# A change to a kernel

A Trainium2 kernel in raw Bass. Each change is traced through the code before it is run; then its result is given, and at the end why.

## The kernel

This version passes the check below. Parts that the changes do not touch are left out, as marked.

~~~python
import concourse.bass as bass
from concourse import mybir
from contextlib import ExitStack
F32 = mybir.dt.float32
I32 = mybir.dt.int32
ONE_HOT = mybir.dt.uint8
ALU = mybir.AluOpType
ACT = mybir.ActivationFunctionType
AX = mybir.AxisListType
P = 128
B, N, D = 8, 2048, 128
RT = N // P
BD = B * D
HEADS, HD = 8, 16
FFN = 2 * D
FC = FFN // P
CMAX = 11
CREST = 10
EMAX = CMAX * P
BLK = 64
# ... lines 21 to 27 stand in the diff
EPS = 1e-5
KINDS = ("gat", "tf", "tf", "gat")
class Chain:
    def __init__(self, eng, sem):
        self.eng, self.sem, self.base, self.n = eng, sem, 0, 0
    def link(self, ins):
        ins.then_inc(self.sem, 1)
        self.n += 1
        self.eng.wait_ge(self.sem, self.base + self.n)
    def loop(self, i, per):
        self.start, self.per = self.base + self.n, per
        self.base, self.n = self.start + i * per, 0
    def end(self, turns):
        assert self.n == self.per, (self.n, self.per)
        self.base, self.n = self.start + turns * self.per, 0
class Semaphores:
    def __init__(self, nc):
        self.nc, self.made = nc, {}
    def get(self, name):
        if name not in self.made:
            self.made[name] = self.nc.alloc_semaphore(name)
        return self.made[name]
    def renew(self):
        if self.made:
            self.nc.clear_and_free_semaphores(list(self.made.values()))
            self.nc.all_engine_barrier()
        self.made = {}
def hold(eng, sem, value):
    eng.wait_ge(sem, value)
    eng.nop(nofuse=True)
def first_edge_tile(t):
    return 0 if isinstance(t, int) and t == 0 else CMAX + CREST * (t - 1)
def edge_tiles(t):
    return CMAX if isinstance(t, int) and t == 0 else CREST
def build(nc, a, out, layers=4):
    ctx = ExitStack()
    with ctx:
        def sb(name, shape, dt=F32):
            return ctx.enter_context(nc.sbuf_tensor(name, shape, dt))
        def ps(name, shape):
            return ctx.enter_context(nc.psum_tensor(name, shape, F32))
        sems = Semaphores(nc)
        sem = sems.get
        xs = nc.dram_tensor("xs", (RT, P, BD), F32).ap()
        ao = nc.dram_tensor("ao", (RT, P, BD), F32).ap()
        qq = nc.dram_tensor("qq", (RT, P, BD), F32).ap()
        si = nc.dram_tensor("si", (RT, P, B), F32).ap()
        kk = nc.dram_tensor("kk", (N, BD), F32).ap()
        vv = nc.dram_tensor("vv", (N, BD), F32).ap()
        sj = nc.dram_tensor("sj", (N, B), F32).ap()
        starts = nc.dram_tensor("starts", (RT, EMAX + P), F32).ap()
        ident = sb("ident", [P, P])
        ones = sb("ones", [P, P])
        below = sb("below", [P, P])
        lane = sb("lane", [P, P])
        edge_id = sb("edge_id", [P, CMAX])
        tile_start = sb("tile_start", [P, CMAX])
        capacity = sb("capacity", [P, RT])
        fits = sb("fits", [P, 1], I32)
        neighbour = sb("neighbour", [P, RT, CMAX], I32)
        local_row = sb("local_row", [P, RT, CMAX])
        row_from = sb("row_from", [P, RT, CMAX])
        row_to = sb("row_to", [P, RT, CMAX])
        spread_bits = sb("spread_bits", [P, RT, CMAX, P], ONE_HOT)
        select_bits = sb("select_bits", [P, RT, CMAX, P], ONE_HOT)
        w = {}
        for L, kind in enumerate(KINDS):
            if kind == "tf":
                w[L] = dict(qkv=sb(f"wqkv{L}", [P, 3 * D]), wo=sb(f"wo{L}", [P, D]), w1=sb(f"w1{L}", [P, FFN]),
# ... lines 97 to 101 left out
        arena = sb("arena", [P, ARENA])
        def carve(*shapes):
# ... lines 104 to 115 left out
            assert at <= ARENA, at
            return views
        bank = [ps(f"bank{i}", [P, 4 * P]) if i in (6, 7) else None for i in range(8)]
        pair = [ps(f"pair{i}", [P, 8 * P]) for i in range(3)]
        bank[0], bank[1] = pair[0][:, 0:512], pair[0][:, 512:1024]
        bank[2], bank[3] = pair[1][:, 0:512], pair[1][:, 512:1024]
        bank[4], bank[5] = pair[2][:, 0:512], pair[2][:, 512:1024]
# ... lines 123 to 131 left out
        nz, adj_rows, block_sum, cum, keep32, table, deg, before, total, over = carve(
            (N,), (2, N), (RT, NBLK), (RT * NBLK,), (RT * NBLK,), (RT, TABW), (RT,), (RT,), (RT,), (RT,))
        adj_rows = adj_rows.bitcast(I32)
        with nc.Block() as block:
# ... lines 136 to 140 left out
            def _(sp):
                def load(t, slot):
                    for src, lo, hi in zip(tile_rows(adj_by_row, t), (0, 1), (1, P)):
                        sp.dma_start(adj_rows[lo:hi, slot:slot + 1, :], src.rearrange("r q n -> q r n")
# ... lines 145 to 147 left out
                with sp.Fori(1, RT // 2) as i:
# ... lines 149 to 152 left out
            def _(act):
                n = 0
                for L, kind in enumerate(KINDS):
# ... lines 156 to 165 left out
                    else:
                        loads = [(w[L]["w"][:, 0:D], a[pre + "W"])]
# ... lines 168 to 201 left out
            def _(v):
# ... lines 203 to 212 left out
                with v.Fori(1, RT // 2) as i:
# ... lines 214 to 251 left out
        with nc.Block() as block:
# ... lines 253 to 258 left out
            def _(act):
                with act.Fori(0, RT) as t:
# ... lines 261 to 265 left out
            def _(g):
# ... lines 267 to 271 left out
                with g.Fori(0, RT // 2) as i:
# ... lines 273 to 279 left out
            def _(pe):
                def step(t):
# ... lines 282 to 289 left out
                    for k in range(3):
                        lo, hi = k * 512, min((k + 1) * 512, EMAX)
                        mm = pe.matmul(bank[1 + k][0:1, 0:hi - lo], ones[:, 0:1], nz[:, lo:hi], start=True, stop=True)
                    mm.then_inc(start_ready, 1)
                step(0)
                with pe.Fori(1, RT) as t:
                    step(t)
            @block.sync
            def _(sp):
                for slot in range(2):
                    sp.sem_inc(start_out[slot], 16)
                with sp.Fori(0, RT // 2) as i:
# ... lines 302 to 307 left out
            def _(v):
# ... lines 309 to 311 left out
                def find_block(t, slot, half):
# ... lines 313 to 345 left out
                    v.wait_ge(start_out[slot], 16 * half + 16)
                    for k in range(3):
                        lo, hi = k * 512, min((k + 1) * 512, EMAX)
                        ins = v.tensor_scalar(start_row[0:1, slot, lo:hi], bank[1 + k][0:1, 0:hi - lo], 1.0, -BIG,
                                              ALU.min, ALU.mult)
                    ins.then_inc(sem("start_made"), 1)
                def find_column(t, slot, half):
                    v.wait_ge(blk_in[slot], 16 * CMAX * (half + 1))
# ... lines 354 to 362 left out
                with v.Fori(0, RT // 2 - 1) as i:
# ... lines 364 to 374 left out
        def given_rows(t):
            return [(src.rearrange("r q b d -> (r q) b d"), lo, hi) for src, lo, hi in zip(tile_rows(x_by_row, t), (0, 1), (1, P))]
        def result_rows(t):
            return [(dst.rearrange("r q b d -> (r q) b d"), lo, hi) for dst, lo, hi in zip(tile_rows(out_by_row, t), (0, 1), (1, P))]
        for L in range(layers):
# ... lines 380 to 382 left out
            project(nc, sem, carve, bank, pair, w[L], KINDS[L], L, ident, tile_rows, x_rows, qq, kk_by_row, vv_by_row, si, sj_by_row)
            sems.renew()
            attend(nc, sem, carve, bank, pair, KINDS[L], L, neighbour, spread_bits, select_bits, ident,
# ... lines 386 to 390 left out
def project(nc, sem, carve, bank, pair, w, kind, L, ident, tile_rows, x_rows, qq, kk_by_row, vv_by_row, si, sj_by_row):
    tf = kind == "tf"
    x_tile, x_turned, stage, small, w_turned = carve((2, BD), (2, 4 * D), (2, 3, BD), (2, 2 * B), (D,))
# ... lines 394 to 400 left out
    with nc.Block() as block:
        @block.sync
        def _(sp):
            def load(t, slot):
                for src, lo, hi in x_rows(t):
                    dst = x_tile[lo:hi, slot, :]
                    sp.dma_start(dst if len(src.shape) == 2 else dst.rearrange("p (b d) -> p b d", b=B), src).then_inc(x_in[slot], 16)
            def store(t, slot):
                sp.wait_ge(evac_v, (4 if tf else 1) * (t + 1))
                sp.wait_ge(evac_a, (4 if tf else 1) * (t + 1))
                if tf:
                    sp.dma_start(qq[bass.ds(t, 1)].rearrange("r q n -> q r n"), stage[:, slot, 0:1, :]).then_inc(out_sem[slot], 16)
                    pieces = [(kk_by_row, stage[:, slot, 1, :]), (vv_by_row, stage[:, slot, 2, :])]
                else:
                    sp.wait_ge(small_v, t + 1)
                    sp.dma_start(si[bass.ds(t, 1)].rearrange("r q n -> q r n"), small[:, slot:slot + 1, 0:B]).then_inc(out_sem[slot], 16)
                    pieces = [(vv_by_row, stage[:, slot, 2, :]), (sj_by_row, small[:, slot, B:2 * B])]
                for view, src in pieces:
                    for dst, lo, hi in zip(tile_rows(view, t), (0, 1), (1, P)):
                        sp.dma_start(dst.rearrange("r q n -> (r q) n"), src[lo:hi]).then_inc(out_sem[slot], 16)
            load(0, 0)
            load(1, 1)
            with sp.Fori(0, RT // 2 - 1) as i:
                for slot in range(2):
                    sp.wait_ge(turned, 2 * (2 * i + slot) + 2)
                    load(2 * i + slot + 2, slot)
                    store(2 * i + slot, slot)
            store(RT - 2, 0)
            store(RT - 1, 1)
# ... lines 430 to 432 left out
        def _(pe):
# ... lines 434 to 438 left out
            def turn(n, k, turn_no):
                slot, half = (k // 2) % 2, k % 2
# ... lines 441 to 444 left out
                for b in range(4):
                    at = (4 * half + b) * D
                    tr = pe.transpose(bank[half][:, b * P:(b + 1) * P], x_tile[:, slot, at:at + D], ident[:])
                tr.then_inc(turned, 1)
            def multiply(n, k):
                half = k % 2
                pe.wait_ge(x_copied, n + 1)
                for b in range(4):
                    lhs = x_turned[:, half, b * P:(b + 1) * P]
                    if tf:
                        if not (isinstance(n, int) and n == 0):
                            pe.wait_ge(evac_a if b % 2 else evac_v, 2 * n - 1 + b // 2)
                        pe.matmul(bank[2 + b][:, 0:3 * D], lhs, w["qkv"][:], start=True, stop=True).then_inc(product, 1)
                    else:
                        if b == 0 and not (isinstance(n, int) and n < 2):
                            pe.wait_ge(evac_a if half else evac_v, n // 2 if isinstance(n, int) else n_half[0])
                        pe.matmul(bank[2 + half][:, b * D:(b + 1) * D], lhs, w["w"][:, 0:D], start=True, stop=True)
                        if b == 0 and half == 0 and not (isinstance(n, int) and n < 4):
                            pe.wait_ge(small_v, (n // 2 if isinstance(n, int) else n_half[0]) - 1)
                        col = 2 * (4 * half + b)
                        mm = pe.matmul(bank[4 + (k // 2) % 2][:, col:col + 2], lhs, w["w"][:, D:D + 2], start=True, stop=True)
# ... lines 466 to 473 left out
            with pe.Fori(1, RT // 2 - 1) as i:
# ... lines 475 to 483 left out
        def evacuate(eng, copy, n, k, done, uses, first):
            slot, half = (k // 2) % 2, k % 2
            mine = 1 if eng is nc.scalar else 0
            if tf:
                for b in (mine, mine + 2):
                    eng.wait_ge(product, 4 * n + b + 1)
                    if not first and half == 0 and b < 2:
                        eng.wait_ge(out_sem[slot], 16 * stores * uses)
                    at = (4 * half + b) * D
                    copy(stage[:, slot, :, at:at + D], bank[2 + b][:, 0:3 * D].rearrange("p (m d) -> p m d", m=3)).then_inc(done, 1)
            elif half == mine:
                eng.wait_ge(product, n + 1)
                if not first:
                    eng.wait_ge(out_sem[slot], 16 * stores * uses)
                copy(stage[:, slot, 2, half * 4 * D:(half + 1) * 4 * D], bank[2 + half]).then_inc(done, 1)
        @block.scalar
        def _(act):
# ... lines 501 to 514 left out
            with act.Fori(1, RT // 2 - 1) as i:
# ... lines 516 to 524 left out
        def _(v):
            def turn(n, k, t, uses, first):
                evacuate(v, v.tensor_copy, n, k, evac_v, uses, first)
                if not tf and k % 2 == 1:
                    slot = (k // 2) % 2
                    v.wait_ge(product, n + 1)
                    v.tensor_copy(small[:, slot, :].rearrange("p (m b) -> p b m", m=2),
                                  bank[4 + slot][:, 0:2 * B].rearrange("p (b m) -> p b m", m=2)).then_inc(small_v, 1)
            for k in range(4):
                turn(k, k, k // 2, 0, True)
            with v.Fori(1, RT // 2) as i:
                for k in range(4):
                    turn(4 * i + k, k, 2 * i + k // 2, i, False)
def attend(nc, sem, carve, bank, pair, kind, L, neighbour, spread_bits, select_bits, ident,
           starts, qq, kk, vv, si, sj, ao, fits, ones, adj_by_row, tile_rows):
    by_edge = attend_by_edge(nc, sem, carve, bank, pair, kind, L, neighbour, spread_bits, select_bits, ident,
                             starts, qq, kk, vv, si, sj, ao)
    dense = attend_dense(nc, sem, carve, bank, pair, kind, L, ident, qq, kk, vv, si, sj, ao, ones, adj_by_row, tile_rows)
    def either(eng, edge_program, dense_program):
        fit = eng.value_load(fits[0:1, 0:1], min_val=0, max_val=1)
        with eng.If(fit == 1):
            edge_program(eng)
        with eng.Else():
            dense_program(eng)
# ... lines 549 to 564 left out
def attend_dense(nc, sem, carve, bank, pair, kind, L, ident, qq, kk, vv, si, sj, ao, ones, adj_by_row, tile_rows):
    tf = kind == "tf"
    H = HEADS if tf else 1
    W = D // H
    SCALE = float(HD) ** -0.5 if tf else 1.0
    KT = N // P
    (keys, values, keys_turned, masked, probs, probs_turned, bias, adj_rows, q_tile, q_heads, o_stage, head_mask, top,
     shift, den, q_pair, k_pair) = carve((KT, D), (KT, D), (N,), (N,), (N,), (N,), (N,), (N,), (D,), (HEADS, P), (D,),
# ... lines 573 to 578 left out
    raised, p_tr, p_copied, summed = new("d_exp"), new("d_p_tr"), new("d_p_copied"), new("d_summed")
    den_step, o_made, o_out = new("d_den"), new("d_o"), new("d_o_out")
    loads = 3 if tf else 3
    def tiles(eng, per_tile, per_batch):
        with eng.Fori(0, RT) as t:
            per_tile(t)
            with eng.Fori(0, B) as b:
                per_batch(t, b, B * t + b)
    nothing = lambda t: None
# ... lines 588 to 599 left out
    def sync(sp):
        sp.wait_ge(made, 2)
        def per_tile(t):
            sp.wait_ge(o_made, H * B * t + 1)
            for src, lo, hi in zip(tile_rows(adj_by_row, t), (0, 1), (1, P)):
                sp.dma_start(adj_rows[lo:hi, :], src.rearrange("r q n -> (r q) n")).then_inc(adj_in, 16)
        def per_batch(t, b, m):
# ... lines 607 to 610 left out
            if tf:
                sp.dma_start(keys, by_tile(kk)[:, :, cols]).then_inc(kv_in, 16)
                sp.dma_start(q_tile, qq[bass.ds(t, 1), :, cols].rearrange("r q n -> (r q) n")).then_inc(kv_in, 16)
# ... lines 614 to 619 left out
            sp.dma_start(ao[bass.ds(t, 1), :, cols].rearrange("r q n -> (r q) n"), o_stage).then_inc(o_out, 16)
        tiles(sp, per_tile, per_batch)
        sp.wait_ge(o_out, 16 * RT * B + 16)
    def tensor(pe):
        def per_batch(t, b, m):
            hold(pe, kv_in, 16 * loads * (m + 1))
            if tf:
# ... lines 627 to 630 left out
                pe.transpose(bank[5][:, 0:P], q_tile, ident[:]).then_inc(q_tr, 1)
            for h in range(H):
# ... lines 633 to 649 left out
                for k in range(KT):
                    mm = pe.matmul(bank[4][:, 0:W], probs_turned[:, k * P:(k + 1) * P], values[:, k, h * W:(h + 1) * W],
                                   start=(k == 0), stop=(k == KT - 1))
                mm.then_inc(summed, 1)
        tiles(pe, nothing, per_batch)
    def scalar(act):
        def per_batch(t, b, m):
            if tf:
                act.wait_ge(k_tr, m + 1)
                for k in range(2):
                    act.copy(keys_turned[:, k * 1024:(k + 1) * 1024], pair[k][:]).then_inc(k_copied, 1)
            for h in range(H):
                n = H * m + h
                if not tf:
                    act.wait_ge(scored, n + 1)
                    for k in range(2):
                        act.copy(masked[:, k * 1024:(k + 1) * 1024], pair[k][:]).then_inc(read, 1)
                act.wait_ge(shifted, n + 1)
                act.wait_ge(o_made, n + 1)
                act.activation(probs, masked, ACT.Exp, bias=shift, scale=SCALE, accum_out=den).then_inc(raised, 1)
                act.wait_ge(p_tr, n + 1)
                for k in range(2):
                    act.copy(probs_turned[:, k * 1024:(k + 1) * 1024], pair[k][:]).then_inc(p_copied, 1)
        tiles(act, nothing, per_batch)
    def vector(v):
        v.wait_ge(made, 2)
        def per_tile(t):
            v.wait_ge(adj_in, 32 * t + 32)
            v.wait_ge(o_made, H * B * t + 1)
            v.tensor_scalar(bias, adj_rows, 0, -BIG, ALU.is_equal, ALU.mult).then_inc(bias_made, 1)
            hold(v, bias_made, t + 1)
        def per_batch(t, b, m):
            if tf:
                v.wait_ge(q_tr, m + 1)
                v.tensor_tensor(q_heads, bank[5][:, 0:P].rearrange("p (a q) -> p a q", a=1).broadcast_to([P, HEADS, P]),
                                head_mask.rearrange("p (h a) -> p h a", a=1).broadcast_to([P, HEADS, P]), ALU.mult
                                ).then_inc(q_masked, 1)
            for h in range(H):
                n = H * m + h
                if tf:
                    v.wait_ge(scored, n + 1)
                    v.wait_ge(raised, n + 1)
                    for k in range(2):
                        cols = slice(k * 1024, (k + 1) * 1024)
                        v.tensor_tensor(masked[:, cols], pair[k][:], bias[:, cols], ALU.add).then_inc(biased, 1)
                    v.wait_ge(biased, 2 * n + 2)
                else:
                    v.wait_ge(read, 2 * n + 2)
                    v.scalar_tensor_tensor(masked, masked, SLOPE, masked, ALU.mult, ALU.max).then_inc(biased, 1)
                    v.wait_ge(biased, 2 * n + 1)
                    v.tensor_tensor(masked, masked, bias, ALU.add).then_inc(biased, 1)
                    v.wait_ge(biased, 2 * n + 2)
                v.tensor_reduce(top, masked, AX.X, ALU.max).then_inc(topped, 1)
                v.wait_ge(topped, n + 1)
                v.tensor_scalar(shift, top, -BIG / 2, -SCALE, ALU.max, ALU.mult).then_inc(shifted, 1)
                v.wait_ge(raised, n + 2)
                v.tensor_scalar(den, den, TINY, None, ALU.max).then_inc(den_step, 1)
                v.wait_ge(den_step, 2 * n + 1)
                v.reciprocal(den, den).then_inc(den_step, 1)
                v.wait_ge(den_step, 2 * n + 2)
                v.wait_ge(summed, n + 1)
                if h == 0:
                    v.wait_ge(o_out, 16 * m + 16)
                v.tensor_scalar(o_stage[:, h * W:(h + 1) * W], bank[4][:, 0:W], den, None, ALU.mult).then_inc(o_made, 1)
        tiles(v, per_tile, per_batch)
    return gpsimd, sync, tensor, scalar, vector
def attend_by_edge(nc, sem, carve, bank, pair, kind, L, neighbour, spread_bits, select_bits, ident,
                   starts, qq, kk, vv, si, sj, ao):
    tf = kind == "tf"
    G = B * HEADS if tf else B
# ... lines 720 to 729 stand in the diff
    q_in = [new("q_in0_"), new("q_in1_")]
    k_landed = [new(f"k_landed{r}_") for r in range(K_RING)]
    v_landed = [new(f"v_landed{r}_") for r in range(V_RING)]
    sj_in = [new("sj_in0_"), new("sj_in1_")]
    start_in, idx_k_made, idx_v_made = new("start_in"), new("idx_k_made"), new("idx_v_made")
    spread_made, spread_q, prod_made, score_made = new("spread_made"), new("spread_q"), new("prod_made"), new("score_made")
    raw_made = new("raw_made")
    tp_full, tp_read = new("tp_full"), new("tp_read")
    scan_fwd, scan_back, shifted, prob_ready = new("scan_fwd"), new("scan_back"), new("shifted"), new("prob_ready")
    select_made, weighted, summed = new("select_made"), new("weighted"), new("summed")
    den_step, o_ready, o_out = new("den_step"), new("o_ready"), [new("o_out0_"), new("o_out1_")]
# ... lines 741 to 746 stand in the diff
        return CHUNK if zero(t) else CREST // 2
    def slot_of(t, c, ring):
        if zero(t):
# ... lines 750 to 761 stand in the diff
    def turn_of_probs(t, m):
        return 5 * t + 4 + m
    def width(t):
        return max(edge_tiles(t) if has(t) else 0, edge_tiles(t - 2) if has(t, 2) else 0)
    def gpsimd(g):
        def step(t, par, half):
            where = lambda idx, c: bass.IndirectOffsetOnAxis(ap=idx[:, par, c:c + 1], axis=0)
            if has(t):
                if has(t, 2):
                    if tf:
                        hold(g, prod_made, g0(t - 1))
                    else:
                        hold(g, raw_made, t - 1)
                g.tensor_copy(idx_k[:, par:par + 1, :], neighbour[:, bass.ds(t, 1), :]).then_inc(idx_k_made, 1)
                hold(g, idx_k_made, t + 1)
            if has(t, 2):
                if has(t, 4):
                    hold(g, weighted, g0(t - 3))
                g.tensor_copy(idx_v[:, par:par + 1, :], neighbour[:, bass.ds(t - 2, 1), :]).then_inc(idx_v_made, 1)
                hold(g, idx_v_made, t - 1)
            for c in range(width(t)):
                if has(t) and c < edge_tiles(t):
                    if tf:
                        slot, _ = slot_of(t, c, K_RING)
                        if not (zero(t) and c < K_RING):
                            hold(g, prod_made, g0(t) + c - K_RING + 1)
                        g.indirect_dma_start(out=k_ring[:, slot, :], out_offset=None, in_=kk, in_offset=where(idx_k, c)
                                             ).then_inc(k_landed[slot], 16)
                    else:
                        g.indirect_dma_start(out=sj_edge[:, par, c, :], out_offset=None, in_=sj, in_offset=where(idx_k, c)
                                             ).then_inc(sj_in[par], 16)
                if has(t, 2) and c < edge_tiles(t - 2):
                    u = t - 2
                    slot, _ = slot_of(u, c, V_RING)
                    if not (zero(u) and c < V_RING):
                        hold(g, weighted, g0(u) + c - V_RING + 1)
                    g.indirect_dma_start(out=v_ring[:, slot, :], out_offset=None, in_=vv, in_offset=where(idx_v, c)
                                         ).then_inc(v_landed[slot], 16)
        steps(g, step)
    def sync(sp):
        def load_q(t, par):
            dst, src = (q_tile[:, par, :], qq) if tf else (q_tile[:, par, 0:B], si)
            sp.dma_start(dst, src[bass.ds(t, 1)].rearrange("r q n -> (r q) n")).then_inc(q_in[par], 16)
        def store(t, par):
            sp.wait_ge(o_ready, t + 1)
            sp.dma_start(ao[bass.ds(t, 1)].rearrange("r q n -> (r q) n"), o_stage[:, par, :]).then_inc(o_out[par], 16)
        def step(t, par, half):
            if has(t, -1):
# ... lines 810 to 817 stand in the diff
                sp.dma_start(row_start[0:G, :], starts[bass.ds(t, 1), :].broadcast_to([G, EMAX + P])).then_inc(start_in, 16)
        load_q(0, 0)
        steps(sp, step)
        store(RT - 1, 1)
        for s in range(2):
            sp.wait_ge(o_out[s], 16 * (RT // 2))
    def tensor(pe):
        def turn_scores(t, k):
            lo, hi = k * GROUP_S, min((k + 1) * GROUP_S, edge_tiles(t))
            pe.wait_ge(score_made, g0(t) + hi if tf else t + 1)
            if not (zero(t) and k == 0):
                hold(pe, tp_read, turn_of_scores(t, k) - 1)
            for c in range(lo, hi):
                tr = pe.transpose(bank[6][0:G, (c - lo) * P:(c - lo + 1) * P], score[:, c, :], ident[:])
            tr.then_inc(tp_full, 1)
        def turn_probs(t, m):
            lo, hi = m * GROUP_P, min((m + 1) * GROUP_P, edge_tiles(t))
            pe.wait_ge(prob_ready, t + 1)
            hold(pe, tp_read, turn_of_probs(t, m) - 1)
            for c in range(lo, hi):
                tr = pe.transpose(bank[6][:, (c - lo) * G:(c - lo + 1) * G], turned[0:G, c * P:(c + 1) * P], ident[0:G, 0:G])
            tr.then_inc(tp_full, 1)
        def spread_queries(t, c, par, half):
            h = int(c >= cut(t))
            if c == 0:
                pe.wait_ge(q_in[par], 16 * half + 16)
            if c in (0, cut(t)):
                pe.wait_ge(spread_made, 2 * t + h + 1)
            lhs = spread[:, h, c - h * cut(t), :]
            if tf:
                slot = slot_of(t, c, 2)[0]
                if not (zero(t) and c < 2):
                    pe.wait_ge(prod_made, g0(t) + c - 1)
                for k in range(2):
                    mm = pe.matmul(pair[slot][:, k * 512:(k + 1) * 512], lhs, q_tile[:, par, k * 512:(k + 1) * 512],
                                   start=True, stop=True)
                mm.then_inc(spread_q, 1)
# ... lines 855 to 874 stand in the diff
                for c in range(min(ahead, edge_tiles(t))):
                    spread_queries(t, c, par, half)
            if tf and has(t, 1):
                turn_scores(t - 1, 2)
            for c in range(CMAX):
                if has(t, 2) and c < edge_tiles(t - 2):
                    sum_values(t - 2, c, par)
                if has(t) and c + ahead < edge_tiles(t):
                    spread_queries(t, c + ahead, par, half)
                if has(t, 1) and c in (3, 4):
# ... lines 885 to 893 stand in the diff
            lo, hi = k * GROUP_S, min((k + 1) * GROUP_S, edge_tiles(t))
            act.wait_ge(tp_full, turn_of_scores(t, k))
            act.copy(turned[0:G, lo * P:hi * P], bank[6][0:G, 0:(hi - lo) * P]).then_inc(tp_read, 1)
        def widen(t, h, bits, wide, used, made):
            if not zero(t):
                act.wait_ge(used, g0(t - 1) + (edge_tiles(t - 1) if h else cut(t - 1)))
            lo, hi = (cut(t), edge_tiles(t)) if h else (0, cut(t))
            act.copy(wide[:, h:h + 1, 0:hi - lo, :], bits[:, bass.ds(t, 1), lo:hi, :]).then_inc(made, 1)
        def step(t, par, half):
            if tf and has(t, 1):
                copy_scores(t - 1, 2)
            if has(t):
                widen(t, 1, spread_bits, spread, spread_q, spread_made)
            if has(t, 2):
                widen(t - 2, 1, select_bits, select, summed, select_made)
            if has(t, 1):
                u, s, C = t - 1, 1 - par, edge_tiles(t - 1)
                act.wait_ge(shifted, u + 1)
                act.activation(turned[0:G, 0:C * P], turned[0:G, 0:C * P], ACT.Exp, scale=SCALE).then_inc(prob_ready, 1)
                for m in range(2):
                    lo, hi = m * GROUP_P, min((m + 1) * GROUP_P, C)
                    act.wait_ge(tp_full, turn_of_probs(u, m))
                    if m == 0 and has(u, 2):
                        act.wait_ge(summed, g0(u - 1))
                    act.copy(prob[:, s, lo:hi, :], bank[6][:, 0:(hi - lo) * G].rearrange("p (c g) -> p c g", g=G)).then_inc(tp_read, 1)
            if has(t, -1):
                widen(t + 1, 0, spread_bits, spread, spread_q, spread_made)
            if has(t, 1):
                widen(t - 1, 0, select_bits, select, summed, select_made)
            if has(t):
                for k in range(2 if tf else 3):
                    copy_scores(t, k)
        widen(0, 0, spread_bits, spread, spread_q, spread_made)
        steps(act, step)
    def vector(v):
        def product(t, c):
            slot, (k_slot, used) = slot_of(t, c, 2)[0], slot_of(t, c, K_RING)
            v.wait_ge(k_landed[k_slot], 16 * used + 16)
            v.wait_ge(spread_q, g0(t) + c + 1)
            if not (zero(t) and c < 2):
                v.wait_ge(score_made, g0(t) + c - 1)
            v.tensor_tensor(prod[:, slot, :], pair[slot][:], k_ring[:, k_slot, :], ALU.mult).then_inc(prod_made, 1)
        def score_of(t, c):
            slot = slot_of(t, c, 2)[0]
            v.wait_ge(prod_made, g0(t) + c + 1)
            if has(t, 1) and c in (0, 2 * GROUP_S):
                v.wait_ge(tp_full, turn_of_scores(t - 1, 1 + c // (2 * GROUP_S)))
            v.tensor_reduce(score[:, c, :], prod[:, slot, :].rearrange("p (g w) -> p g w", w=W), AX.X, ALU.add
                            ).then_inc(score_made, 1)
        def scores_gat(t, par, half):
            C = edge_tiles(t)
            v.wait_ge(spread_q, g0(t) + C)
            v.wait_ge(sj_in[par], 16 * (CREST * (half + 1) + (CMAX - CREST if par == 0 else 0)))
# ... lines 947 to 953 stand in the diff
                                   ).then_inc(score_made, 1)
        def shift(t):
            E = edge_tiles(t) * P
            v.wait_ge(tp_read, turn_of_scores(t, 2))
            v.wait_ge(start_in, 16 * t + 16)
            if not zero(t):
                v.wait_ge(shifted, t)
            v.tensor_tensor_scan(row_max[0:G, 0:E], row_start[0:G, 0:E], turned[0:G, 0:E], -BIG, ALU.add, ALU.max
                                 ).then_inc(scan_fwd, 1)
            v.wait_ge(scan_fwd, t + 1)
            back = row_max[0:G, 0:E][:, ::-1]
            v.tensor_tensor_scan(back, row_start[0:G, 1:E + 1][:, ::-1], back, -BIG, ALU.add, ALU.max
                                 ).then_inc(scan_back, 1)
# ... lines 967 to 977 stand in the diff
                            prob[:, par, c, :].rearrange("p (g a) -> p g a", a=1).broadcast_to([P, G, W]), ALU.mult
                            ).then_inc(weighted, 1)
        def divide(t, par, uses):
# ... lines 981 to 993 stand in the diff
                if has(t, 2):
                    weigh(t - 2, 0, par)
                for c in range(CMAX):
                    if has(t) and c < edge_tiles(t):
                        product(t, c)
                    if has(t, 2) and c + 1 < edge_tiles(t - 2):
                        weigh(t - 2, c + 1, par)
                    if has(t) and c < edge_tiles(t):
                        score_of(t, c)
# ... lines 1003 to 1017 stand in the diff
    x_tile, o_tile, y, normal, z, moved_z, stats, mv, sd, rs, shift = carve(
        (2, BD), (2, BD), (2, BD), (2, BD), (2, BD), (2, BD), (B, 6), (2, B, 2), (2, B), (2, B), (2, B))
    new = lambda name: sem(f"{name}{L}")
    x_in, o_in = [new("px0_"), new("px1_")], [new("po0_"), new("po1_")]
    stored = [new("st0_"), new("st1_")]
    y_made, stats_made, moments, roots, inverse, factors = new("y_made"), new("stats_made"), new("moments"), new("roots"), new("inverse"), new("factors")
    normed, scaled, moved = new("normed"), new("scaled"), new("moved")
    x_loads, stores = len(x_rows(0)), len(y_rows(0))
    def turns(eng, turn):
        for k in range(4):
            turn(k, k % 2, k // 2)
        with eng.Fori(2, RT // 2 - 1) as i:
            turn(2 * i, 0, i)
            turn(2 * i + 1, 1, i)
        for k in range(RT - 2, RT + 3):
            turn(k, k % 2, k // 2)
    def has(k, lag=0):
        return not isinstance(k, int) or 0 <= k - lag < RT
    as3 = lambda x: x.rearrange("p (b d) -> p b d", b=B)
    with nc.Block() as block:
        @block.sync
        def _(sp):
            def load(t, par):
                for src, lo, hi in x_rows(t):
                    sp.dma_start(x_tile[lo:hi, par, :] if len(src.shape) == 2 else as3(x_tile[lo:hi, par, :]), src
                                 ).then_inc(x_in[par], 16)
                sp.dma_start(o_tile[:, par, :], ao[bass.ds(t, 1)].rearrange("r q n -> (r q) n")).then_inc(o_in[par], 16)
            def turn(k, par, i):
                if has(k, -2):
                    sp.wait_ge(y_made, k + 1)
                    load(k + 2, par)
                if has(k, 3):
                    sp.wait_ge(moved, k - 2)
                    for dst, lo, hi in y_rows(k - 3):
                        src = moved_z[lo:hi, 1 - par, :]
                        sp.dma_start(dst, src if len(dst.shape) == 2 else as3(src)).then_inc(stored[1 - par], 16)
            load(0, 0)
            load(1, 1)
            turns(sp, turn)
            for s in range(2):
                sp.wait_ge(stored[s], 16 * stores * (RT // 2))
        @block.scalar
        def _(act):
            def turn(k, par, i):
                if has(k, 1):
                    t, s = k - 1, 1 - par
                    act.wait_ge(factors, k)
                    if has(t, 2):
                        act.wait_ge(scaled, t - 1)
                    for b in range(B):
                        ins = act.activation(normal[:, s, b * D:(b + 1) * D], y[:, s, b * D:(b + 1) * D], ACT.Identity,
                                             bias=shift[:, s, b:b + 1], scale=rs[:, s, b:b + 1])
                    ins.then_inc(normed, 1)
                if has(k):
                    act.wait_ge(moments, k + 1)
                    if has(k, 2):
                        act.wait_ge(inverse, k - 1)
                    act.activation(sd[:, par, :], mv[:, par, :, 1], ACT.Sqrt, bias=eps_col[:, 0:1]).then_inc(roots, 1)
            turns(act, turn)
        @block.vector
        def _(v):
            def turn(k, par, i):
                if has(k, 1):
                    s = 1 - par
                    v.wait_ge(roots, k)
                    v.reciprocal(rs[:, s, :], sd[:, s, :]).then_inc(inverse, 1)
                    v.wait_ge(inverse, k)
                    v.scalar_tensor_tensor(shift[:, s, :], mv[:, s, :, 0], -1.0, rs[:, s, :], ALU.mult, ALU.mult
                                           ).then_inc(factors, 1)
                if has(k):
# ... lines 1088 to 1095 left out
                    for b in range(B):
# ... lines 1097 to 1099 left out
                    for b in range(B):
                        ins = v.bn_aggr(mv[:, par, b, :], stats[:, b, :])
                    ins.then_inc(moments, 1)
                if has(k, 2):
# ... lines 1104 to 1106 left out
                    v.tensor_tensor(as3(z[:, par, :]), as3(normal[:, par, :]), w["gb"][:, 0:1, :].broadcast_to([P, B, D]),
# ... lines 1108 to 1110 left out
        def _(g):
            def turn(k, par, i):
                if has(k, 2):
# ... lines 1114 to 1116 left out
                    g.tensor_tensor(as3(moved_z[:, par, :]), as3(z[:, par, :]), w["gb"][:, 1:2, :].broadcast_to([P, B, D]),
                                    ALU.add).then_inc(moved, 1)
            turns(g, turn)
def post_tf(nc, sem, carve, bank, w, L, ident, eps_col, x_rows, ao, y_rows):
# ... lines 1121 to 1137 left out
    def turns(eng, turn):
        for k in range(8):
            turn(k, k % 4, k // 4)
        with eng.Fori(2, GROUPS // 4 - 1) as i:
# ... lines 1142 to 1145 left out
    def has(k, lag=0):
        return not isinstance(k, int) or 0 <= k - lag < GROUPS
    as3 = lambda x: x.rearrange("p (b d) -> p b d", b=4)
    row = lambda r: r.broadcast_to([P, 4, D])
    with nc.Block() as block:
        @block.sync
        def _(sp):
            def turn(k, j, i):
                if has(k, 5) and (j - 5) % 2 == 1:
# ... lines 1155 to 1158 left out
                    for dst, lo, hi in y_rows(t):
                        sp.dma_start(dst, tile_in[lo:hi]).then_inc(stored[s4 // 2], 16)
# ... lines 1161 to 1213 left out
        def _(act):
            def load(n, j, t):
# ... lines 1216 to 1220 left out
                for src, lo, hi in x_rows(t):
                    act.dma_start(x_tile[lo:hi, j:j + 2, :].rearrange("p h n -> p (h n)"), src).then_inc(x_in[par], 16)
# ... lines 1223 to 1228 left out
            def normalise(n, s, y, normal, rs, shift, sems):
# ... lines 1230 to 1233 left out
                for b in range(4):
                    ins = act.activation(normal[:, s, b * D:(b + 1) * D], y[:, s, b * D:(b + 1) * D], ACT.Identity,
                                         bias=shift[:, s, b:b + 1], scale=rs[:, s, b:b + 1])
# ... lines 1237 to 1274 left out
        def _(v):
            def factors(n, s, sd, mv, rs, shift, sems):
# ... lines 1277 to 1282 left out
                v.scalar_tensor_tensor(shift[:, s, :], mv[:, s, :, 0], -1.0, rs[:, s, :], ALU.mult, ALU.mult).then_inc(made, 1)
# ... lines 1284 to 1354 left out
_INS = ['x', 'adj'] + [f'L{L}_gnn_{n}' for L in (0, 3) for n in ('W', 'a_src', 'a_dst', 'ln_gamma', 'ln_beta')] + \
       [f'L{L}_gnn_{n}' for L in (1, 2) for n in ('Wq', 'Wk', 'Wv', 'Wo', 'bo', 'ln1_g', 'ln1_b', 'W1', 'b1', 'W2', 'b2',
                                                  'ln2_g', 'ln2_b')]
def kernel(**inputs):
# ... lines 1359 to 1368 left out
    out = nc.dram_tensor("out_0_dram", (B, N, D), _mybir.dt.float32, kind="ExternalOutput").ap()
# ... lines 1370 to 1372 left out
~~~

## The check

Each version is built for the chip and then run in the instruction-level simulator with its race detector on. The run must end, and the outputs must be finite and agree with the reference within bounds. A version can fail by a data race, a semaphore race, a deadlock, NaN or inf, wrong values, a read of memory that it has not written, or a refusal by the build. The simulator fills memory that was never written with NaN and refuses most reads of bytes that still belong to an earlier tile. The race detector takes semaphore waits and drains, with what follows from them, as order. Queue order serves between TensorE's matmuls and transposes, except in the row-tile case below; on another engine it does not order a compute instruction's write after an earlier compute instruction's read, whatever the distance. It also counts as data races, when nothing orders them, two engines on one PSUM bank and 32-partition quadrant, reads included; two matmuls from different row tiles of one tiling mode into one bank and quadrant; and two Pool instructions in which different Q7 cores both read or both write the same 16 partitions, the cores being counted from each operand's start partition. A wait on an engine's compute instruction covers its earlier compute instructions. Most reads of SBUF or PSUM bytes last written under another tensor's name are refused, padding included.

## Change 1, to the kernel above

~~~diff
--- before.py
+++ after.py
@@ -21,7 +21,7 @@
 NBLK = N // BLK
 COL_OFS, COL_ROW, COL_LOC = NBLK, NBLK + 1, NBLK + 2
 TABW = NBLK + 3
-ARENA = 30208
+ARENA = 33792
 BIG = 1.0e30
 TINY = 1.0e-30
 SLOPE = 0.2
@@ -720,10 +720,12 @@
     W = BD // G
     SCALE = float(HD) ** -0.5 if tf else 1.0
     K_RING, V_RING = (5, 5) if tf else (0, 10)
+    WEIGHTED = 5
+    LATE = 2 if tf else 3
     CHUNK = CMAX - CREST // 2
     (q_tile, k_ring, v_ring, prod, weighted_v, o_stage, spread, select, score, row_start, turned, row_max, prob, den,
      idx_k, idx_v, sj_edge, raw) = carve(
-        (2, BD), (max(K_RING, 1), BD if tf else 1), (V_RING, BD), (2, BD if tf else 1), (2, BD), (2, BD), (2, CHUNK, P), (2, CHUNK, P), (CMAX, G),
+        (2, BD), (max(K_RING, 1), BD if tf else 1), (V_RING, BD), (2, BD if tf else 1), (WEIGHTED, BD), (2, BD), (2, CHUNK, P), (2, CHUNK, P), (CMAX, G),
         (EMAX + P,), (EMAX,), (EMAX,), (2, CMAX, G), (G,), (2, CMAX), (2, CMAX), (2, CMAX, 1 if tf else G), (CMAX, B))
     idx_k, idx_v = idx_k.bitcast(I32), idx_v.bitcast(I32)
     new = lambda name: sem(f"{name}{L}")
@@ -741,6 +743,9 @@
     zero = lambda t: isinstance(t, int) and t == 0
     g0 = first_edge_tile
     GROUP_S, GROUP_P = 4, 8
+    spread_at = lambda par, lo, hi: pair[0][:, par * 512 + lo:par * 512 + hi]
+    sums_at = lambda par: pair[2] if tf else pair[1 + par]
+    den_at = lambda par: bank[7][:, 0:G] if tf else bank[7][:, par * G:(par + 1) * G]
     def has(t, lag=0):
         return not isinstance(t, int) or 0 <= t - lag < RT
     def cut(t):
@@ -750,12 +755,12 @@
             return c % ring, c // ring
         return (CMAX + c) % ring, (CREST // ring) * (t - 1) + (CMAX + c) // ring
     def steps(eng, step):
-        for t in range(4):
+        for t in range(6):
             step(t, t % 2, t // 2)
-        with eng.Fori(2, RT // 2 - 1) as i:
+        with eng.Fori(3, RT // 2 - 1) as i:
             step(2 * i, 0, i)
             step(2 * i + 1, 1, i)
-        for t in range(RT - 2, RT + 2):
+        for t in range(RT - 2, RT + LATE):
             step(t, t % 2, t // 2)
     def turn_of_scores(t, k):
         return 5 * t + 1 + k
@@ -810,8 +815,8 @@
                 if has(t, 1):
                     sp.wait_ge(spread_q, g0(t))
                 load_q(t + 1, 1 - par)
-            if has(t, 3):
-                store(t - 3, 1 - par)
+            if has(t, LATE + 1):
+                store(t - LATE - 1, (par + LATE + 1) % 2)
             if has(t):
                 if has(t, 1):
                     sp.wait_ge(scan_back, t)
@@ -855,20 +860,20 @@
             else:
                 if c == 0 and has(t, 2):
                     pe.wait_ge(raw_made, t - 1)
-                pe.matmul(pair[par][:, c * B:(c + 1) * B], lhs, q_tile[:, par, 0:B], start=True, stop=True).then_inc(spread_q, 1)
+                pe.matmul(spread_at(par, c * B, (c + 1) * B), lhs, q_tile[:, par, 0:B], start=True, stop=True).then_inc(spread_q, 1)
         def sum_values(t, c, par):
             h = int(c >= cut(t))
-            if c == 0 and not zero(t):
-                pe.wait_ge(o_ready, t)
+            if c == 0 and has(t, LATE - 1):
+                pe.wait_ge(o_ready, t - LATE + 2)
             if c in (0, cut(t)):
                 pe.wait_ge(select_made, 2 * t + h + 1)
             pe.wait_ge(weighted, g0(t) + c + 1)
-            slot = slot_of(t, c, 2)[0]
+            slot = slot_of(t, c, WEIGHTED)[0]
             lhs = select[:, h, c - h * cut(t), :]
             ends = dict(start=(c == 0), stop=(c == edge_tiles(t) - 1))
             for k in range(2):
-                pe.matmul(pair[2][:, k * 512:(k + 1) * 512], lhs, weighted_v[:, slot, k * 512:(k + 1) * 512], **ends)
-            pe.matmul(bank[7][:, 0:G], lhs, prob[:, par, c, :], **ends).then_inc(summed, 1)
+                pe.matmul(sums_at(par)[:, k * 512:(k + 1) * 512], lhs, weighted_v[:, slot, k * 512:(k + 1) * 512], **ends)
+            pe.matmul(den_at(par), lhs, prob[:, par, c, :], **ends).then_inc(summed, 1)
         def step(t, par, half):
             ahead = 2 if tf else CMAX
             if has(t):
@@ -885,9 +890,8 @@
                     turn_probs(t - 1, c - 3)
                 if has(t) and tf and c in (5, 8):
                     turn_scores(t, int(c == 8))
-                if has(t) and not tf and c == 7:
-                    for k in range(3):
-                        turn_scores(t, k)
+                if has(t) and not tf and c in (6, 7, 8):
+                    turn_scores(t, c - 6)
         steps(pe, step)
     def scalar(act):
         def copy_scores(t, k):
@@ -947,7 +951,7 @@
             if not zero(t):
                 v.wait_ge(score_made, t)
                 v.wait_ge(tp_full, turn_of_scores(t - 1, 2))
-            v.tensor_tensor(raw[:, 0:C, :], pair[par][:, 0:C * B].rearrange("p (c b) -> p c b", b=B),
+            v.tensor_tensor(raw[:, 0:C, :], spread_at(par, 0, C * B).rearrange("p (c b) -> p c b", b=B),
                             sj_edge[:, par, 0:C, :], ALU.add).then_inc(raw_made, 1)
             v.wait_ge(raw_made, t + 1)
             v.scalar_tensor_tensor(score[:, 0:C, :], raw[:, 0:C, :], SLOPE, raw[:, 0:C, :], ALU.mult, ALU.max
@@ -967,11 +971,11 @@
             v.wait_ge(scan_back, t + 1)
             v.tensor_tensor(turned[0:G, 0:E], turned[0:G, 0:E], row_max[0:G, 0:E], ALU.subtract).then_inc(shifted, 1)
         def weigh(t, c, par):
-            slot, (v_slot, used) = slot_of(t, c, 2)[0], slot_of(t, c, V_RING)
+            slot, (v_slot, used) = slot_of(t, c, WEIGHTED)[0], slot_of(t, c, V_RING)
             if c == 0:
                 v.wait_ge(tp_read, turn_of_probs(t, 1))
-            if not (zero(t) and c < 2):
-                v.wait_ge(summed, g0(t) + c - 1)
+            if not (zero(t) and c < WEIGHTED):
+                v.wait_ge(summed, g0(t) + c - WEIGHTED + 1)
             v.wait_ge(v_landed[v_slot], 16 * used + 16)
             v.tensor_tensor(weighted_v[:, slot, :].rearrange("p (g w) -> p g w", w=W),
                             v_ring[:, v_slot, :].rearrange("p (g w) -> p g w", w=W),
@@ -981,13 +985,13 @@
             v.wait_ge(summed, g0(t) + edge_tiles(t))
             if not zero(t):
                 v.wait_ge(o_ready, t)
-            v.tensor_scalar(den, bank[7][:, 0:G], TINY, None, ALU.max).then_inc(den_step, 1)
+            v.tensor_scalar(den, den_at(par), TINY, None, ALU.max).then_inc(den_step, 1)
             v.wait_ge(den_step, 2 * t + 1)
             v.reciprocal(den, den).then_inc(den_step, 1)
             v.wait_ge(den_step, 2 * t + 2)
             if has(t, 2):
                 v.wait_ge(o_out[par], 16 * uses)
-            v.tensor_tensor(o_stage[:, par, :].rearrange("p (g w) -> p g w", w=W), pair[2][:].rearrange("p (g w) -> p g w", w=W),
+            v.tensor_tensor(o_stage[:, par, :].rearrange("p (g w) -> p g w", w=W), sums_at(par)[:].rearrange("p (g w) -> p g w", w=W),
                             den.rearrange("p (g a) -> p g a", a=1).broadcast_to([P, G, W]), ALU.mult).then_inc(o_ready, 1)
         def step(t, par, half):
             if tf:
@@ -1003,15 +1007,17 @@
                     if has(t, 1) and c == 1:
                         shift(t - 1)
             else:
-                if has(t, 1):
-                    shift(t - 1)
                 for c in range(CMAX):
                     if has(t, 2) and c < edge_tiles(t - 2):
                         weigh(t - 2, c, par)
+                    if has(t, 1) and c == 2:
+                        shift(t - 1)
+                    if has(t, LATE) and c == 4:
+                        divide(t - LATE, 1 - par, half + (par - LATE) // 2)
                     if has(t) and c == 5:
                         scores_gat(t, par, half)
-            if has(t, 2):
-                divide(t - 2, par, half - 1)
+            if tf and has(t, LATE):
+                divide(t - LATE, par, half - 1)
         steps(v, step)
     return gpsimd, sync, tensor, scalar, vector
 def post_gat(nc, sem, carve, bank, w, L, ident, eps_col, x_rows, ao, y_rows):
~~~

### Trace

1. Hunks in order.
 - ARENA goes from 30208 to 33792 words.
 - New `WEIGHTED = 5` and `LATE = 2 if tf else 3`; `weighted_v` grows from 2 slots to 5.
 - New PSUM views: `spread_at` (pair[0], one 512-column half per parity), `sums_at` (tf pair[2]; gat pair[1] or pair[2] by parity), `den_at` (bank 7; in gat columns 0:8 or 8:16 by parity).
 - `steps` peels 6 steps, loops from 3, and ends at RT + LATE.
 - Sync stores tile t-LATE-1.
 - PE: spread output moves, the `o_ready` wait is loosened, `weighted_v` slots go mod 5, sums and denominators move, and gat `turn_scores` is spread over c = 6, 7, 8.
 - Vector: raw reads `spread_at`; `weigh` uses 5 slots; `divide` reads the new views; the gat step puts `shift` at c == 2 and `divide(t-3)` at c == 4.

2. Space. The tf carve in words: q 2048, k 5120, v 5120, prod 2048, weighted 5120, o 2048 (21504); spread and select 3072 (24576); score 704, row_start 1536, turned and row_max 2816, prob 1408, den 64, indices 44, sj 22, raw 88. The total is 31258, under 33792. The gat carve is about 27463. The added 3584 words are 14 KiB per partition. The arena is 135168 bytes and the two bit tables take 45056; the printed rest is small, but some weight shapes are left out, so the full SBUF sum cannot be formed. The printed parts leave roughly 27 KiB below the 208 KiB usable.

3. `steps` with RT = 16: tiles 0..5, then Fori(3, 7) gives 6..13, then 14..17 for tf and 14..18 for gat. Every step is covered once. With six peeled steps, `has(t, 4)` and `has(t, 5)` are decided on integers before the loop. Store parity in gat: (par+4)%2 = par for tile t-4; in tf: (par+3)%2 = 1-par for t-3. The last stored tile inside is 14 in both kinds, and `store(RT - 1, 1)` takes 15. These close.

4. `divide(t - LATE, 1 - par, half + (par - LATE) // 2)`: for t = 2i, (0-3)//2 = -2, tile 2i-3, odd, uses i-2. For t = 2i+1, (1-3)//2 = -1, tile 2i-2, even, uses i-1. Both equal tile//2, as `16 * uses` on `o_out[par]` needs.

5. `weighted_v` ring. `slot_of(t, c, 5)`: for t >= 1 the slot is (11+c)%5, and 10 edge tiles per later tile keep it constant. `weigh` waits `summed >= g0(t)+c-4`, which is the sum of the tile five earlier, the one that used the slot. PE waits `weighted >= g0(t)+c+1`. The ring is ordered both ways.

6. Deadlock in gat? At step t Vector does weigh(t-2, 0..2), then shift(t-1), which needs `tp_read` of turn_scores(t-1, 2), issued by PE at step t-1, c = 8. PE at step t, c = 3 does turn_probs(t-1), needing `prob_ready` after that shift; before it PE needs, of Vector's work in step t, nothing later than weigh(t-2, 3), which follows the shift but does not wait on turn_probs(t-1). divide(t-3) needs sums finished in PE step t-1. scores_gat(t) at c = 5 follows, and PE at c = 6 takes turn_scores(t, 0). weigh(t-2, 0) needs turn_probs(t-2, 1), done in step t-1. No cycle appears.

7. Spread buffers in gat: spread(t) writes bank 0 or 1 by parity and waits `raw_made >= t-1`, so the raw read of tile t-2 is done. Raw of tile t-1 may still be running, but it reads the other bank. That is a true double buffer by bank.

8. Sums in gat: sum_values(u) waits, at c == 0, `pe.wait_ge(o_ready, t - LATE + 2)`, which is u-1, so divide(u-2) is done. divide(u-1) may still be reading, from pair[1 + other parity]: banks 2,3 against 4,5. These are disjoint.

9. Denominators in gat: is the same loosened wait enough for `den_at(par)`? It is `bank[7][:, par*8:(par+1)*8]`, so both parities share bank 7, on all 128 partitions. The columns differ, the bank and quadrants do not. Take step 3: PE runs sum_values(1, c). For c = 0, `has(1, 2)` is false, so there is no `o_ready` wait; it needs `select_made` and `weighted >= 11 + c + 1`. It then issues `pe.matmul(den_at(1), ...)` into bank 7, columns 8:16.

10. On Vector in step 3 the queue is weigh(1,0), weigh(1,1), weigh(1,2), shift(2), weigh(1,3), weigh(1,4), then divide(0) at c == 4. divide(0) waits `summed >= g0(0)+11 = 11`, met by tile 0's sums alone, and then reads `den_at(0)`, bank 7, columns 0:8, through `v.tensor_scalar(den, den_at(par), ...)`. Does anything put sum_values(1, 0..4) before that read? weigh(1,4) waits `summed >= 11+4-4 = 11`, which again covers tile 0 only. Does anything put the read before them? They need `weighted` 12..16, all incremented ahead of divide(0). Neither holds, so the matmuls at c = 0..4 into bank 7 are unordered with the Vector read of bank 7.

11. Does shift(2) between them give an order? It waits `tp_read`, tied to PE's turn_scores(2, 2) in step 2, before the step 3 sums, and `start_in`, raised by Sync's `row_start` load. No. From c = 5 on, weigh(1,5) follows divide(0), so only the first five matmuls are exposed. A middle trip is the same: u = 8 waits `o_ready >= 7`, which covers divide(6), and divide(7) is still to come. The PSUM page of the Trainium skill states that two engines on one bank and quadrant collide even at disjoint columns; the check counts that as a data race.

12. Remaining places. In tf `den_at` is a single view and the wait is `o_ready >= t`, so divide(t-1) is finished; tf is ordered. The `start=True` of the new parity clears has_written bits over bank 7, but the earlier group is complete on the PE queue, so its data stay. `prob[:, s]` is rewritten only after `summed >= g0(u-1)`, so the sums of u-2 are done.

13. Weighing. Layer 0 is gat, so the exposed bank 7 pair is met in the first attention pass, from step 3 on, and no semaphore closes it on any schedule. Space, ring, parities and liveness hold on the printed lines. The forecast is a data race on PSUM bank 7 between the denominator matmul of one tile and the denominator read of the previous tile.

Verdict before the run: it fails with a data race (chance of passing: 4 in 100).

### Result

The version failed with a data race.

~~~text
PsumBankConflict: PSUM bank conflict (core 0): DVE READ(bank7) and the earlier PE WRITE(bank7) both use PSUM bank 1, partitions 0-31, and nothing orders them: the earlier instruction is PE instruction #747 and engine DVE is only synchronized with PE instructions through #728.
Prior Instruction I-3198 :  PE Matmult out=[dt.float32@bank7_set+8:[[512, 128], [1, 8]]] in=[dt.float32@arena_set+27075:[[33792, 128], [1, 8]], dt.float32@arena_set+21251:[[33792, 128], [1, 128]]] start_tensor_calc=False stop_tensor_calc=False tile_size=(128, 128) tile_position=(0, 0)  update:S[summed0]++1
Current Instruction I-4559 : DVE TensorScalarPtr wait:S[summed0]>=11 out=[dt.float32@arena_set+27147:[[33792, 128], [1, 8]]] in=[dt.float32@bank7_set:[[512, 128], [1, 8]], 0.000000000000000000000000000001] op0=AluOpType.max reverse0=False op1=AluOpType.bypass reverse1=False apply_transpose=False is_tensor_scalar_addr=False is_scalar_tensor_tensor=False is_tensor_tensor_scan=False negate_second_output=False  update:S[den_step0]++1
~~~

## Trying a fix

Steps 9 and 10 found this: I-3198 writes `bank7_set+8` (`den_at(1)`), I-4559 reads `bank7_set` (`den_at(0)`), waiting only `summed0` >= 11. With the other banks taken, the matmul must wait for the previous tile's denominator read, counted by `den_step`.

~~~diff
--- before.py
+++ after.py
@@ -874,4 +874,6 @@
             for k in range(2):
                 pe.matmul(sums_at(par)[:, k * 512:(k + 1) * 512], lhs, weighted_v[:, slot, k * 512:(k + 1) * 512], **ends)
+            if not tf and c == 0 and not zero(t):
+                pe.wait_ge(den_step, 2 * t - 1)
             pe.matmul(den_at(par), lhs, prob[:, par, c, :], **ends).then_inc(summed, 1)
         def step(t, par, half):
~~~

The read of tile t-1 raises `den_step` to 2(t-1)+1, so 2t-1 puts it before tile t's first denominator matmul. The risk is a deadlock: that read follows `weigh(t, 4)`, but with five slots those weighings need only sums up to tile t-1, and `shift` needs score turns of the step before. The paired sum banks and late divide stay. A later fault in a tf layer could still have been hidden. Chance of passing: 86 in 100.

The patched version passed the check.

The pass confirms that the wait orders the two accesses without a deadlock; it was not run on a chip. It cures the fault, but gives up overlap: after c = 0's value matmuls, PE's queue stands until `divide` reads the old denominator. "must wait" is false: `spread_at` holds two banks where one would do, since raw(t-1) is finished before spread(t), so a bank could be freed for the second denominator.

## Why change 1 failed

One PSUM bank and quadrant may serve only one engine at a time, even at disjoint columns. The PSUM page of the Trainium skill says that such an overlap raises `PSUM_COLLISION` and mostly returns wrong data to readers, so on a chip the fault is real: whenever the two overlap, the error can be raised and the denominator read can be wrong. In the first kernel `if c == 0 and not zero(t): pe.wait_ge(o_ready, t)` held each tile's sums until the previous `divide` had finished.

The trace in hindsight. Steps 9 and 10 decided it: one bank for both parities, and `divide(0)` satisfied by tile 0's sums while tile 1's proceed. The message's "PSUM bank 1" is the bank in which the tensor named `bank7` lies. The reported matmul is c = 2, inside the named c = 0..4: in the gat carve `select` starts at word 20995, and 21251 is two blocks of 128 further.

Step 7 has a false sentence, "Raw of tile t-1 may still be running". Before PE reaches spread(t) it has run `turn_scores(t-1, 0)`, which waits `score_made >= t`, and that score follows raw(t-1). So raw(t-1) is finished, and the second spread bank gave no overlap.

Step 2's SBUF total rested partly on left-out weight shapes. Its "roughly 27 KiB" is also too high for the printed parts: it omits the printed `qkv`, `wo` and `w1` shapes, 6 KiB over the two tf layers, and with them about 21 KiB is left. The build and the patched version's pass with the same `ARENA` settle that doubt. That pass also bears out the ring, parity and liveness steps on the simulator, with the added wait in place.

To carry over. When a wait is loosened so that one engine may access one tile's PSUM view beside another engine's access to the previous tile's, check that every double-buffered view, the small denominator included, changes bank or 32-partition quadrant and not only columns; a view that keeps both still needs its accesses ordered by a wait.
